# Process the attention chunks in a new order, with the 276-column chunk first, and adapt the table slots, job draining, projection order and layer 3 row loading

A Trainium2 kernel in Tile, reviewed for correctness before it was run.

## The reference

~~~python
import numpy as np
import jax
import jax.numpy as jnp
def _softmax(x, axis=-1):
    return jax.nn.softmax(x, axis=axis)
def _gelu(x):
    return jax.nn.gelu(x, approximate=True)
def _silu(x):
    return jax.nn.silu(x)
def _sigmoid(x):
    return jax.nn.sigmoid(x)
def _layernorm(x, axis=-1, eps=1e-5):
    m = jnp.mean(x, axis=axis, keepdims=True)
    v = jnp.var(x, axis=axis, keepdims=True)
    return (x - m) / jnp.sqrt(v + eps)
def _scatter_add(tgt, idx, src, axis=0):
    return tgt.at[idx].add(src)
def _segment_sum(src, seg, n):
    return jax.ops.segment_sum(src, seg, n)
kernel_name = 'mk_adj_resnorm_d4_adj_512_45ee3c'
def setup_inputs(seed: int = 0):
    np.random.seed(seed)
    _w = jnp.asarray
    def _rec_inputs():
        import jax
        import jax.numpy as jnp
        _gk = jax.random.key(seed)
        x = 4.136e-05 + 0.9999 * jax.random.normal(jax.random.fold_in(_gk, 1), (2708, 512), jnp.float32)
        _a = jax.random.bernoulli(jax.random.fold_in(_gk, 2), 0.00295421, (2708, 2708))
        _a = jnp.logical_or(_a, jnp.swapaxes(_a, -1, -2))
        _af = _a.astype(jnp.float32)
        adj = _af
        return x, adj
    x, adj = _rec_inputs()
    def _L0_gnn_setup():
        import jax, jax.numpy as jnp
        import numpy as np
        N = 16384
        D_IN = 512
        D_OUT = 512
        AVG_DEG = 32.0
        key = jax.random.key(seed)
        k1, k2, k3, k4 = jax.random.split(key, 4)
        p = AVG_DEG / N
        adjacency = (jax.random.uniform(k1, (N, N)) < p).astype(jnp.float32)
        adjacency = jnp.maximum(adjacency, adjacency.T)
        node_degree = jnp.sum(adjacency, axis=1, keepdims=True) + 1.0
        x = jax.random.normal(k2, (N, D_IN), dtype=jnp.float32)
        W = jax.random.normal(k3, (D_IN, D_OUT), dtype=jnp.float32) * (1.0 / np.sqrt(D_IN))
        b = jax.random.normal(k4, (D_OUT,), dtype=jnp.float32) * 0.01
        return {'x': x, 'adjacency': adjacency, 'node_degree': node_degree, 'W': W, 'b': b}
    _L0_gnn_all = _L0_gnn_setup()
    _L0_gnn_in = {k: v for k, v in _L0_gnn_all.items() if k in ('W', 'b', )}
    del _L0_gnn_all
    def _L1_gnn_setup():
        import jax, jax.numpy as jnp
        import numpy as np
        EPS = 1e-08
        key = jax.random.key(seed)
        k1, k2, k3, k4 = jax.random.split(key, 4)
        N, IN, OUT = (8192, 512, 512)
        x = jax.random.normal(k1, (N, IN), dtype=jnp.float32)
        adj = jax.random.uniform(k2, (N, N), dtype=jnp.float32)
        W = jax.random.normal(k3, (OUT, IN), dtype=jnp.float32) * (1.0 / np.sqrt(IN))
        b = jax.random.normal(k4, (OUT,), dtype=jnp.float32) * 0.01
        return {'x': x, 'adj': adj, 'W': W, 'b': b}
    _L1_gnn_all = _L1_gnn_setup()
    _L1_gnn_in = {k: v for k, v in _L1_gnn_all.items() if k in ('W', 'b', )}
    del _L1_gnn_all
    def _L2_gnn_setup():
        import jax, jax.numpy as jnp
        import numpy as np
        N = 8192
        D = 512
        L = 2
        NEG_SLOPE = 0.01
        def _gat_layer(x, W, adj):
            proj = x @ W
            Wh, Ws = jnp.split(proj, 2, axis=-1)
            scores = Wh @ Ws.T
            a = jax.nn.softmax(scores, axis=-1) * adj
            out = a @ Wh
            out = out + x
            return jax.nn.leaky_relu(out, NEG_SLOPE)
        key = jax.random.key(seed)
        k1, k2, k3 = jax.random.split(key, 3)
        inputs = jax.random.normal(k1, (N, D), dtype=jnp.float32)
        adj = jax.random.randint(k2, (N, N), 0, 2).astype(jnp.float32)
        W_stack = jax.random.normal(k3, (L, D, 2 * D), dtype=jnp.float32) * (1.0 / np.sqrt(D))
        return {'inputs': inputs, 'adj': adj, 'W_stack': W_stack}
    _L2_gnn_all = _L2_gnn_setup()
    _L2_gnn_in = {k: v for k, v in _L2_gnn_all.items() if k in ('W_stack', )}
    del _L2_gnn_all
    def _L3_gnn_setup():
        import jax, jax.numpy as jnp
        import numpy as np
        N = 8192
        D_IN = 512
        HEADS = 8
        DPH = 512 // HEADS
        EDGE_P = 0.01
        key = jax.random.key(seed)
        k1, k2, k3 = jax.random.split(key, 3)
        H = jax.random.normal(k1, (N, D_IN), dtype=jnp.float32)
        adj = (jax.random.uniform(k2, (N, N)) < EDGE_P).astype(jnp.float32)
        limit = float(np.sqrt(6.0 / (D_IN + DPH)))
        W = jax.random.uniform(k3, (HEADS, D_IN, DPH), jnp.float32, -limit, limit)
        b = jnp.zeros((HEADS, DPH), jnp.float32)
        return {'H': H, 'adj': adj, 'W': W, 'b': b}
    _L3_gnn_all = _L3_gnn_setup()
    _L3_gnn_in = {k: v for k, v in _L3_gnn_all.items() if k in ('W', 'b', )}
    del _L3_gnn_all
    return {
        "x": x,
        "adj": adj,
        "L0_gnn_W": _L0_gnn_in["W"],
        "L0_gnn_b": _L0_gnn_in["b"],
        "L1_gnn_W": _L1_gnn_in["W"],
        "L1_gnn_b": _L1_gnn_in["b"],
        "L2_gnn_W_stack": _L2_gnn_in["W_stack"],
        "L3_gnn_W": _L3_gnn_in["W"],
        "L3_gnn_b": _L3_gnn_in["b"],
    }
def reference(x, adj, L0_gnn_W, L0_gnn_b, L1_gnn_W, L1_gnn_b, L2_gnn_W_stack, L3_gnn_W, L3_gnn_b):
    import jax
    import jax.numpy as jnp
    def _L0_gnn_ref(x, adjacency, node_degree, W, b):
        import jax, jax.numpy as jnp
        import numpy as np
        N = 16384
        D_IN = 512
        D_OUT = 512
        AVG_DEG = 32.0
        n = adjacency.shape[0]
        a_hat = adjacency + jnp.eye(n, dtype=adjacency.dtype)
        dinv = jax.lax.rsqrt(node_degree)
        a_norm = dinv * a_hat * dinv
        pooled = a_norm @ x + x
        return jax.nn.relu(pooled @ W + b)
    def _L1_gnn_ref(x, adj, W, b):
        import jax, jax.numpy as jnp
        import numpy as np
        EPS = 1e-08
        deg = adj.sum(axis=1)
        dis = (deg + EPS) ** (-0.5)
        a_norm = dis[:, None] * adj * dis[None, :]
        h = a_norm @ x
        return h @ W.T + b
    def _L2_gnn_ref(inputs, adj, W_stack):
        import jax, jax.numpy as jnp
        import numpy as np
        N = 8192
        D = 512
        L = 2
        NEG_SLOPE = 0.01
        def _gat_layer(x, W, adj):
            proj = x @ W
            Wh, Ws = jnp.split(proj, 2, axis=-1)
            scores = Wh @ Ws.T
            a = jax.nn.softmax(scores, axis=-1) * adj
            out = a @ Wh
            out = out + x
            return jax.nn.leaky_relu(out, NEG_SLOPE)
        x = inputs
        for l in range(W_stack.shape[0]):
            x = _gat_layer(x, W_stack[l], adj)
        return x
    def _L3_gnn_ref(H, adj, W, b):
        import jax, jax.numpy as jnp
        import numpy as np
        N = 8192
        D_IN = 512
        HEADS = 8
        DPH = 512 // HEADS
        EDGE_P = 0.01
        H_ = jnp.einsum('nd,hde->hne', H, W)
        out = jnp.einsum('nm,hme->hne', adj, H_) + b[:, None, :]
        return jnp.transpose(out, (1, 0, 2)).reshape(H.shape[0], HEADS * DPH)
    deg = jnp.maximum((adj != 0).astype(jnp.float32).sum(-1), 1.0)
    x = _layernorm(x + _L0_gnn_ref(x, adj, deg[..., None], L0_gnn_W, L0_gnn_b), axis=-1)
    x = _layernorm(x + _L1_gnn_ref(x, adj, L1_gnn_W, L1_gnn_b), axis=-1)
    x = _layernorm(x + _L2_gnn_ref(x, adj, L2_gnn_W_stack), axis=-1)
    x = _layernorm(x + _L3_gnn_ref(x, adj, L3_gnn_W, L3_gnn_b), axis=-1)
    return x
~~~

## The kernel before

This version passed the check below.

Parts that the change does not touch are left out, as marked.

~~~python
from contextlib import ExitStack
import concourse.bass as bass
import concourse.tile as tile
from concourse import mybir
from concourse.masks import make_identity
from concourse._compat import with_exitstack
FP = mybir.dt.float32
FR = mybir.dt.float32r
BF = mybir.dt.bfloat16
I32 = mybir.dt.int32
U8 = mybir.dt.uint8
AF = mybir.ActivationFunctionType
ALU = mybir.AluOpType
AX = mybir.AxisListType
PSUM = bass.MemoryType.PSUM
DRAM = bass.MemoryType.DRAM
P = 128
N = 2708
D = 512
NB = 22
NP = NB * P
DC = D // P
BANK = 512
CH = [(0, 512), (512, 512), (1024, 512), (1536, 512), (2048, 384), (2432, 276)]
GROUPS = [(0, 4), (4, 8), (8, 12), (12, 16), (16, 19), (19, 22)]
GW = 256
NG = NP // GW
SW = 452
SCHUNKS = [(c, min(SW, N - c)) for c in range(0, N, SW)]
QUARTERS, QW = 4, P // 4
ONLY, REST = 2, 4
LISTS = QUARTERS * ONLY + REST
PAD = 16
PAIR = D + 2 * P
FAR = 4096
PAGES, WIDES = 82, 11
TWO = 3
LN_EPS = 1e-5
DEG_EPS = 1e-8
SLOPE = 0.01
def rows_of(i):
    return min(P, N - i * P)
class Ordered:
    def __init__(self, tc):
        self.tc, self.last = tc, {}
        for name in ("tensor", "vector", "scalar", "gpsimd", "sync"):
            setattr(self, name, OrderedEngine(self, getattr(tc.nc, name)))
class OrderedEngine:
    def __init__(self, owner, engine):
        self.owner, self.engine = owner, engine
    def __getattr__(self, name):
        call = getattr(self.engine, name)
        def issue(*args, **kw):
            ins = call(*args, **kw)
            engine, last = ins.ins.engine, self.owner.last
            if engine in last:
                self.owner.tc.add_manual_dep(
                    ins.ins,
                    last[engine],
                    mybir.DependencyInfo(
                        mybir.DependencyClass.NoSync, mybir.DependencyReason.DATA
                    ),
                    reason="order of issue",
                )
            last[engine] = ins.ins.name
            return ins
        return issue
class Kernel:
    def __init__(self, ctx, tc, x_in, x_t, adj, adj_t, w0, b0, w1, b1, w2, w2_t, w3, b3, out):
# ... lines 70 to 75 left out
        const = ctx.enter_context(tc.tile_pool(name="const", bufs=1))
        self.small = ctx.enter_context(tc.tile_pool(name="small", bufs=4))
        scratch = ctx.enter_context(tc.tile_pool(name="scratch", bufs=1, space=DRAM))
        tile_ = lambda name, shape, dt: const.tile(shape, dt, tag=name, name=name)
# ... lines 80 to 93 left out
        self.saved = [
            [scratch.tile([P, D], FP, tag=f"x{s}_{i}", name=f"x{s}_{i}") for i in range(NB)]
            for s in range(3)
        ]
        self.between = [
            scratch.tile([P, D], FP, tag=f"y_{i}", name=f"y_{i}") for i in range(NB)
        ]
        self.masks = [
            scratch.tile([P, NB, w], U8, tag=f"mask{k}", name=f"mask{k}")
            for k, (_, w) in enumerate(CH)
        ]
        self.turned = [
            [
                scratch.tile([P, DC, w], FP, tag=f"t{s}_{k}", name=f"t{s}_{k}")
# ... lines 108 to 138 left out
    def load_w(self, pool, src, width, name, bufs=1):
        w = pool.tile([P, DC, width], FP, tag="w", name=name, bufs=bufs)
        self.nc.gpsimd.dma_start(w, src.rearrange("(c p) f -> p c f", p=P))
        return w
    def rsqrt(self, dst, src, eps, nc=None):
        nc = nc or self.nc
        p, n = dst.shape
        v = self.small.tile([P, 4], FP, tag="rs_v", name="rs_v")[:p, :n]
        y = self.small.tile([P, 4], FP, tag="rs_y", name="rs_y")[:p, :n]
        t = self.small.tile([P, 4], FP, tag="rs_t", name="rs_t")[:p, :n]
# ... lines 149 to 155 left out
    def layernorm(self, dst, r, nc=None):
        nc = nc or self.nc
        p = r.shape[0]
        st = self.small.tile([P, 6], FP, tag="ln_st", name="ln_st")[:p]
        mv = self.small.tile([P, 2], FP, tag="ln_mv", name="ln_mv")[:p]
        rstd = self.small.tile([P, 1], FP, tag="ln_r", name="ln_r")[:p]
# ... lines 162 to 165 left out
    def transposed(self, pool, src, name):
        ps = pool.tile([P, DC, P], FP, tag="tr", name=f"tr_{name}")
# ... lines 168 to 170 left out
    def times_w(self, pool, src, w, lo, name):
        ps = pool.tile([P, D], FP, tag="mm", name=f"mm_{name}")
# ... lines 173 to 177 left out
    def attention(self, before, after):
        nc, tc, small = self.nc, self.tc, self.small
        with ExitStack() as ctx:
            pool = lambda name, bufs, **kw: ctx.enter_context(
                tc.tile_pool(name=name, bufs=bufs, **kw)
# ... lines 183 to 187 left out
            x = [gat.tile([P, D], FP, tag=f"x{i}", name=f"x{i}") for i in range(NB)]
            z = [gat.tile([P, D], FP, tag=f"z{i}", name=f"z{i}") for i in range(NB)]
            for i in range(NB):
                nc.gpsimd.dma_start(x[i], before[i])
            wst = gat.tile([P, DC, N], FP, tag="wst", name="wst")
            smat = [gat.tile([P, NP], FP, tag=f"s{k}", name=f"s{k}") for k in range(2)]
            for s in smat:
                nc.gpsimd.memset(s[:, N:], 0.0)
            def scores(i):
                s = smat[i % 2]
                mx = small.tile([P, len(SCHUNKS)], FP, tag="mx", name=f"mx{i}")
                ps = self.transposed(ps_tr, z[i], f"wh{i}")
                wht = turned.tile([P, DC, P], FP, tag="t", name=f"wht{i}")
                nc.vector.tensor_copy(wht, ps)
                for k, (c0, cw) in enumerate(SCHUNKS):
                    sp = ps_mm.tile([P, D], FP, tag="mm", name=f"sp{i}_{k}")
# ... lines 204 to 221 left out
            def softmax(i, mx):
                s = smat[i % 2]
                nmax = small.tile([P, 1], FP, tag="nmax", name=f"nmax{i}")
                den = small.tile([P, 1], FP, tag="den", name=f"den{i}")
                rden = small.tile([P, 1], FP, tag="rden", name=f"rden{i}")
# ... lines 227 to 229 left out
                for c0, cw in SCHUNKS:
                    a = adjp.tile([P, SW], FP, tag="a", name=f"gat_a{i}_{c0}")
# ... lines 232 to 234 left out
            def weigh(i):
                s = smat[i % 2]
                acc = ps_acc.tile([P, D], FP, tag="acc", name=f"acc2_{i}")
                groups = [list(range(c, min(c + 4, NB))) for c in range(0, NB, 4)]
                def turn_group(k):
                    ps = ps_tr.tile([P, 4, P], FP, tag="tr", name=f"etr{i}_{k}")
                    et = etp.tile([P, 4, P], FP, tag="et", name=f"et{i}_{k}")
# ... lines 242 to 258 left out
            def finish(i, acc, rden, last):
                r = rows.tile([P, D], FP, tag="row", name=f"r2_{i}")
# ... lines 261 to 264 left out
                first = rows.tile([P, D], FP, tag="before", name=f"xb{i}", bufs=2)
# ... lines 266 to 270 left out
            for layer in range(2):
                w = self.load_w(wpool, self.w2[layer], 2 * D, f"w_2{layer}")
                for i in range(NB):
                    ps = self.transposed(ps_tr, x[i], f"x{i}")
                    xt = turned.tile([P, DC, P], FP, tag="t", name=f"xt{i}")
                    nc.scalar.copy(xt, ps)
                    ws = rows.tile([P, D], FP, tag="row", name=f"ws{i}")
# ... lines 278 to 291 left out
    def general(self):
        nc, tc, small = self.nc, self.tc, self.small
        ones, ones_b, rdeg, dis = self.ones[:, 0:1], self.ones_b[:, 0:1], self.rdeg, self.dis
        def layer(number, source, weights, scale, bias, epilogue):
            with ExitStack() as ctx:
                pool = lambda name, bufs, **kw: ctx.enter_context(
                    tc.tile_pool(name=name, bufs=bufs, **kw)
# ... lines 299 to 304 left out
                bt = zp.tile([P, D], FP, tag="bias", name=f"g_b{number}")
                nc.gpsimd.dma_start(bt, bias.partition_broadcast(P))
                x = [zp.tile([P, D], FP, tag=f"x{i}", name=f"g_x{i}") for i in range(NB)]
                z = [zp.tile([P, D], FP, tag=f"z{i}", name=f"g_z{i}") for i in range(NB)]
                for i in range(NB):
                    nc.gpsimd.dma_start(x[i], source[i])
                for i in range(NB):
                    xt = turned.tile([P, DC, P], FP, tag="t", name=f"g_xt{i}")
# ... lines 313 to 318 left out
                def count(g, at):
                    some = ap.tile([P, NB, GW], BF, tag="some", name=f"some{g}", bufs=1)
                    part = ap.tile([P, GW], FP, tag="part", name=f"part{g}")
# ... lines 322 to 325 left out
                    def rest():
                        for j in range(GW // P):
                            i = g * (GW // P) + j
                            ps = ps_mm.tile([P, 2], FP, tag="mm", name=f"deg{i}")
# ... lines 330 to 340 left out
                            deg = small.tile([P, 2], FP, tag="deg", name=f"deg_sb{i}")
# ... lines 342 to 346 left out
                for g in range(NG):
                    at = ap.tile([P, NB, GW], FP, tag="at", name=f"g_at{number}_{g}")
# ... lines 349 to 353 left out
                    for j in range(GW // P):
                        i = g * (GW // P) + j
                        acc = ps_acc.tile([P, D], FP, tag="acc", name=f"g_acc{number}_{i}")
# ... lines 357 to 366 left out
                        r = rows.tile([P, D], FP, tag="row", name=f"g_r{number}_{i}")
                        o = rows.tile([P, D], FP, tag="o", name=f"g_o{number}_{i}")
# ... lines 369 to 389 left out
        layer(1, self.saved[0], self.w1, dis, self.b1, end1)
        self.attention(self.saved[1], self.saved[2])
        layer(3, self.saved[2], self.w3, None, self.b3, end3)
    def other_weights(self):
        nc = self.nc
        with self.tc.tile_pool(name="ps_bad", bufs=1, space=PSUM) as ps_bad:
            total = self.small.tile([P, 1], FP, tag="bad_sum", name="bad_sum")
            nc.vector.tensor_reduce(total, self.bad, AX.X, ALU.add)
            ps = ps_bad.tile([P, 1], FP, tag="bad", name="bad_ps")
            nc.tensor.matmul(ps, self.ones, total, start=True, stop=True)
            flag = self.small.tile([P, 1], I32, tag="flag", name="flag")
            nc.vector.tensor_scalar_min(flag, ps, 1.0)
        return nc.values_load(flag[0:1, 0:1])
def blocks_of(k):
    c0, cw = CH[k]
    return [(c0 // P + q, q * P, min(P, cw - q * P)) for q in range(-(-cw // P))]
# ... lines 406 to 412 left out
class Layer:
    def __init__(self, number, source, weights, bias):
        self.number, self.source, self.weights, self.bias = number, source, weights, bias
        self.hi, self.lo = [None] * NB, [None] * NB
        self.rows = [None] * NB
        self.acc, self.ht, self.done, self.part = {}, {}, {}, {}
        self.mv = {}
        self.begun = {}
        self.loaded = set()
class Run:
    def __init__(self, *layers):
        self.layers, self.before, self.phase = layers, None, 0
        self.seq = [
            (ly, k, g) for ly in layers for k in range(len(CH)) for g in range(len(GROUPS))
        ]
class Fast:
    def __init__(self, kernel):
        self.k, self.tc = kernel, kernel.tc
        self.nc = Ordered(kernel.tc)
    def page(self, name, dtype=FP, shape=(P, BANK)):
        return self.pages.tile(list(shape), dtype, tag="page", name=name)
    def wide(self, name, shape=(P, D + P)):
        return self.wides.tile(list(shape), FP, tag="wide", name=name)
    def bank(self, half, name, shape=(P, BANK)):
        return self.banks[half % 2].tile(list(shape), FP, tag="bank", name=name)
    def run(self):
        kernel, nc = self.k, self.nc
        with ExitStack() as ctx:
            pool = lambda name, bufs, **kw: ctx.enter_context(
                self.tc.tile_pool(name=name, bufs=bufs, reuse_waits="tile", **kw)
# ... lines 443 to 448 left out
            l1 = Layer(1, kernel.saved[0], kernel.w1, kernel.b1)
            l3 = Layer(3, kernel.saved[2], kernel.w3, kernel.b3)
            self.attention = attention = Attention(self)
            self.jobs, self.due, self.other, self.beats = [], None, 1, 0
            run = Run(l0, l1)
            for t in range(len(run.seq)):
                self.step(run, t)
            attention.project(attention.layers[0], 0)
            for g in range(3):
                self.ends(run, g)
                if g == 1:
                    attention.project(attention.layers[0], 1)
            run = Run(l3)
            run.seq = [(l3, k, g) for k in range(TWO) for g in range(4)]
            run.seq += [(l3, k, g) for g in (4, 5) for k in range(2)]
            run.seq += [(l3, k, g) for k in range(2, TWO) for g in (4, 5)]
            run.seq += [(l3, k, g) for k in range(TWO, len(CH)) for g in range(len(GROUPS))]
            attention.run(self.early(run))
            for j in range(*GROUPS[5]):
                l3.rows[j] = attention.made[j]
            for t in range(4 * TWO, len(run.seq)):
                self.step(run, t)
            ly, k = run.before
            parts = self.project(ly, k)
            for some in (parts[:-1], parts[-1:]):
                made = []
                for i, n, ps in some:
                    made.append((i, n, self.combine(ly, k, len(made), i, n, ps)))
                self.finish(ly, k, made)
    def work(self, engine):
        while self.jobs:
# ... lines 480 to 484 left out
            self.due = next(job, None)
            if self.due is not None:
                return
            self.jobs.pop(0)
    def beat(self):
        self.beats += 1
        if self.beats % 3 != 1:
            self.work(("DVE", "", "PE")[self.beats % 3])
    def packed(self, k):
        while self.jobs and self.jobs[0][0] <= k:
            self.work("PE")
            self.work("DVE")
    def early(self, run):
# ... lines 498 to 504 left out
        for t in range(4 * TWO):
# ... lines 506 to 508 left out
            if t < 2:
                self.attention.need(GROUPS[t + 2][1] - 1)
            self.load(*seq[t + 2])
            if t == 4:
                self.load_weights(ly)
            if t == 4 * TWO - 1:
                self.attention.need(GROUPS[4][1] - 1)
                for j in range(*GROUPS[4]):
                    ly.rows[j] = self.attention.made[j]
            self.prepare(*seq[t + 1])
            if g == 3:
                ly.begun[k] = []
            for n, j in enumerate(range(*GROUPS[g])):
                if t == 0:
                    self.multiply(ly, k, g, [j])
                else:
                    self.multiply(ly, k, g, ds=[n])
                if g == 3:
                    b = self.page(f"begun{k}_{n}")
                    self.nc.scalar.copy(b[:, : CH[k][1]], ly.acc[k][n][:, : CH[k][1]])
                    ly.begun[k].append(b)
                self.attention.advance(2 * cost(CH[k][1]))
                yield True
    def statistics(self, mv, q, r, n):
        nc = self.nc
        st = self.small.tile([P, 6], FP, tag="st", name="st")
        nc.vector.bn_stats(st[:n], r[:n])
        nc.vector.bn_aggr(mv[:n, q, :], st[:n])
    def means(self, few):
        mv = self.small.tile([P, DC, 2], FP, tag="mv", name="mv")
# ... lines 539 to 544 left out
    def normalizing(self, mv, rows):
        nc, small = self.nc, self.small
        m = len(rows)
        y = small.tile([P, DC], FP, tag="y", name="y")[:, :m]
# ... lines 549 to 565 left out
    def rsqrt(self, dst, src, eps):
        nc, small = self.nc, self.small
        p, n = dst.shape
        y = small.tile([P, DC], FP, tag="rs_y", name="rs_y")[:p, :n]
        t = small.tile([P, DC], FP, tag="rs_t", name="rs_t")[:p, :n]
        v = small.tile([P, DC], FP, tag="rs_v", name="rs_v")[:p, :n]
# ... lines 572 to 579 left out
    def turn(self, rows, k, half, name, dst, queue):
        nc, cw = self.nc, CH[k][1]
        for c in range(DC):
            ps = self.bank(half, f"tr_{name}_{c}")
            for q, (r, n) in enumerate(rows):
                nc.tensor.transpose(
                    ps[:, q * P : q * P + n], r[:n, bass.ts(c, P)], self.k.ident[:n, :n]
# ... lines 587 to 616 left out
    def fold(self, ly, x, s):
# ... lines 618 to 621 left out
        if ly.number == 1:
            t = self.small.tile([P, 1], FP, tag="dis_f", name="dis_f")
# ... lines 624 to 627 left out
    def load(self, ly, k, g):
# ... lines 629 to 631 left out
        ly.loaded.add((k, g))
        js = range(*GROUPS[g])
        if ly.number == 0:
            tiles = []
            for j in js:
                if k == 0:
                    self.load_rows(ly, j)
                at = self.wide(f"at{ly.number}_{k}_{j}")
                tiles.append(at)
                if j < NB - 1:
                    self.nc.sync.dma_start(
                        at[:, :cw], self.k.adj_t[bass.ts(j, P), c0 : c0 + cw]
                    )
                    continue
                few = self.k.adj_t[j * P : j * P + QW, c0 : c0 + cw]
                for d in range(DC):
                    self.nc.sync.dma_start(at[d * QW : (d + 1) * QW, :cw], few)
            ly.done["at", k, g] = tiles
        else:
            self.load_bytes(ly, k, g)
        if k == 0 and ly.number == 3 and g < 4:
            for j in range(*GROUPS[g]):
                self.load_rows(ly, j)
        if ly.number == 0 and g == (2 if k else 4):
            xt = [self.page(f"xt{k}_{c}") for c in range(DC)]
            for c in range(DC):
                self.nc.gpsimd.dma_start(xt[c][:, :cw], self.k.x_t[:, c, c0 : c0 + cw])
            ly.done["xt", k] = xt
    def load_bytes(self, ly, k, g):
        if ("bytes", k, g) in ly.loaded:
            return
        ly.loaded.add(("bytes", k, g))
        (j0, j1), cw = GROUPS[g], CH[k][1]
        at = self.page(f"at{ly.number}_{k}_{g}", U8, (P, DC, cw))
        self.nc.sync.dma_start(at[:, : j1 - j0, :], self.k.masks[k][:, j0:j1, :])
        ly.done["bytes", k, g] = at
        ly.done["at", k, g] = [at[:, q, :] for q in range(j1 - j0)]
    def prepare(self, ly, k, g, between=None, late=False):
        nc, (c0, cw) = self.nc, CH[k]
        ats = ly.done.pop(("at", k, g), None)
        if ats is None:
            return
        ms = []
        for j, at in zip(range(*GROUPS[g]), ats):
            if k == 0:
                self.halve(ly, j)
            m = self.page(f"m{ly.number}_{k}_{j}", FR)
            nc.scalar.copy(m[:, :cw], at[:, :cw])
            ms.append(m)
            if between:
                between()
                between = None
        ly.done["m", k, g] = ms
        if ly.number == 0:
            self.examining = self.examine(ly, k, g, ats)
# ... lines 687 to 690 left out
        if ly.number == 1:
            at = ly.done.pop(("bytes", k, g))
            if late:
                return lambda: self.note(k, g, at)
            self.note(k, g, at)
    def note(self, k, g, at):
        (c0, cw), (j0, j1) = CH[k], GROUPS[g]
        feeds = self.k.feeds.rearrange("p i q j -> p j (i q)")
        i0, full = c0 // QW, cw // QW
        sets = [(j0, j1, P)] if j1 < NB else [(j0, j1 - 1, P), (j1 - 1, j1, QW)]
        for q0, q1, n in ((0, full, QW), (full, -(-cw // QW), cw % QW)):
            for a, b, rows in sets if q0 < q1 else ():
                v = at[:rows, a - j0 : b - j0, q0 * QW : q0 * QW + (q1 - q0) * n]
                self.nc.vector.tensor_reduce(
                    feeds[:rows, a:b, i0 + q0 : i0 + q1],
# ... lines 706 to 712 left out
    def examine(self, ly, k, g, ats):
        nc, cw = self.nc, CH[k][1]
        b0 = GROUPS[g][0]
        if g == 0:
            ly.part[k] = self.page(f"part{k}", BF, (P, 2, BANK))
        odd = self.page(f"odd{k}_{g}", BF)
        for q in range(0, len(ats), 2):
            some = self.page(f"some{k}_{g}_{q}", BF, (P, 2, BANK))
            m = min(2, len(ats) - q)
            for h in range(m):
                at = ats[q + h][:, :cw]
                n = k * NB + b0 + q + h
                nc.scalar.copy(some[:, h, :cw], at)
                nc.vector.scalar_tensor_tensor(
                    odd[:, :cw],
# ... lines 728 to 783 left out
    def degree_ends(self, ly, k):
# ... lines 785 to 800 left out
        cnt = self.small.tile([P, DC], FP, tag="cnt", name=f"cnt_sb{k}")[:, :n]
# ... lines 802 to 1003 left out
    def index(self, k):
        nc, kernel = self.nc, self.k
        i0, n, nq = CH[k][0] // P, len(blocks_of(k)), QUARTERS
        tile_ = lambda tag, shape, dt: self.lists.tile(shape, dt, tag=tag, name=f"{tag}{k}")
# ... lines 1008 to 1018 left out
        def ranks(name, f, up):
# ... lines 1020 to 1022 left out
            return ps
        def over_quarters(to, a, b, f):
            nc.vector.tensor_add(a, f[:, :, 0, :], f[:, :, 1, :])
            nc.vector.tensor_add(b, f[:, :, 2, :], f[:, :, 3, :])
# ... lines 1027 to 1073 left out
        def examine():
            top = tile_("top", [P, n], FP)
            nc.vector.tensor_reduce(top, place_r, AX.X, ALU.max)
            for q, (i, _, _) in enumerate(blocks_of(k)):
                room = sum(t >= nq * ONLY for ts in lists_of(i) for t in ts) * P
                nc.vector.tensor_scalar(
# ... lines 1080 to 1115 left out
    def one_hot(self, s, row, which):
# ... lines 1117 to 1128 left out
        tile_ = lambda tag, w: self.lists.tile([P, NB, w], BF, tag=tag, name=f"{tag}{s}", bufs=2)
# ... lines 1130 to 1133 left out
            which.unsqueeze(2).to_broadcast([P, NB, LISTS]),
            ALU.is_equal,
        )
        nc.vector.tensor_scalar_mul(both[:, :, :LISTS], hit, kernel.node[:, 0:1])
        nc.vector.tensor_mul(
            both[:, :, LISTS:], hit, kernel.block.unsqueeze(2).to_broadcast([P, NB, LISTS])
        )
        return rows, both
class Chunk:
    def __init__(self, ly, k):
        self.ly, self.k, self.cw = ly, k, CH[k][1]
        self.name = f"{ly.number}_{k}"
        self.blocks = blocks_of(k)
        self.s, self.masks, self.ends = {}, {}, []
        self.softened = 0
        self.fetched, self.rden = [], None
        self.x, self.first = {}, {}
        self.mv = None
        self.to_weigh = []
        for q, (i, _, _) in enumerate(self.blocks):
            ts = lists_of(i)
            self.to_weigh += [(q, t, t is ts[0], t is ts[-1]) for t in ts]
        self.to_fetch = [(q, t) for q, ts, _, _ in self.to_weigh for t in ts]
        self.first_fetch = self.to_fetch[0]
class AttentionLayer:
    def __init__(self, number, pairs):
        self.number, self.pairs = number, pairs
        self.w, self.mixed, self.xt, self.wst = [], [], {}, {}
class Attention:
    AHEAD = WIDES - 1
    def __init__(self, fast):
# ... lines 1165 to 1167 left out
        self.scratch = self.k.ctx.enter_context(
            tc.tile_pool(name="pairs", bufs=1, space=DRAM)
        )
        self.pairs = [
            [
                self.scratch.tile([NP, 2 * PAIR + D], FP, tag=f"p{a}{b}", name=f"pairs{a}{b}")
# ... lines 1174 to 1177 left out
        self.mixed = self.scratch.tile([DC, P, D], FP, tag="mixed", name="mixed")
        self.layers = [AttentionLayer(a, self.pairs[a]) for a in range(2)]
        self.clock, self.fetch_free, self.pending = 0.0, 0.0, []
    def blank(self):
        t, n = self.page("blank"), NP - N
        self.nc.gpsimd.memset(t, 0.0)
        for pairs in (p for ly in self.pairs for p in ly):
            self.nc.sync.dma_start(
                pairs[N:, : 2 * PAIR + D].rearrange("j (r d) -> j r d", d=D),
                t[:n, :].unsqueeze(1).to_broadcast([n, (2 * PAIR + D) // D, D]),
            )
    def begin(self, step):
        if step == 0:
            self.load_w(self.layers[0])
        else:
            self.load_xt(self.layers[0], step - 1)
            if step == 2:
                self.load_xt(self.layers[0], 2)
    def mix(self, a):
        nc = self.nc
# ... lines 1198 to 1203 left out
        def end(m):
# ... lines 1205 to 1208 left out
            else:
                self.layers[a].mixed.append(t)
        for e in range(DC):
            for c, m in [(e, m) for m in range(DC)] if a == 0 else [(c, e) for c in range(DC)]:
# ... lines 1213 to 1221 left out
    def load_w(self, ly):
        for c in range(DC):
# ... lines 1224 to 1226 left out
            if ly.number == 0:
                t = self.page(f"mixed_{c}")
                self.nc.sync.dma_start(t, self.mixed[c])
                ly.mixed.append(t)
    def load_xt(self, ly, k):
        if k >= len(CH) or k in ly.xt:
            return
# ... lines 1234 to 1331 left out
    def shift_rows(self, ch):
        nc = self.nc
        ps = self.bank(1, f"tr_top{ch.name}", (P, DC, P))
        for q, (_, lo, n) in enumerate(ch.blocks):
            nc.tensor.transpose(ps[:n, q, :], ch.top[:, lo : lo + n], self.k.ident)
        mx = self.f.small.tile([P, DC], FP, tag="mx", name=f"mx{ch.name}")
# ... lines 1338 to 1344 left out
    def parts(self, ch):
        full = ch.cw // P
        return [p for p in ((0, full, P), (full, len(ch.blocks), ch.cw % P)) if p[0] < p[1]]
    def shift_columns(self, ch):
        nc = self.nc
        ps = self.bank(1, f"tr_mx{ch.name}")
        for q, (_, lo, n) in enumerate(ch.blocks):
            nc.tensor.transpose(ps[:, lo : lo + n], ch.wide[:n, q, :], self.k.ident[:n, :n])
        ch.shift = self.page(f"shift{ch.name}")
        nc.scalar.copy(ch.shift[:, : ch.cw], ps[:, : ch.cw])
    def load_masks(self, ch):
        for j0, j1 in GROUPS:
            a = self.page(f"a{ch.name}_{j0}", U8, (P, DC, ch.cw))
            self.nc.sync.dma_start(a[:, : j1 - j0, :], self.k.masks[ch.k][:, j0:j1, :])
            for j in range(j0, j1):
                ch.masks[j] = a[:, j - j0, :]
    def soften(self, ch):
        nc, v, cw = self.nc, ch.softened, ch.cw
        ch.softened += 1
        if v < NB:
            if v == 0 and ch.k >= 2:
                assert not self.chunks[ch.k - 2].to_fetch
            n = rows_of(v)
            s = ch.s[v][:n, :cw]
            nc.vector.tensor_sub(s, s, ch.shift[:n, :cw])
            nc.scalar.activation(s, s, AF.Exp)
        j = v - 1
        if j < 0:
            return
        n = rows_of(j)
        s = ch.s[j][:n, :cw]
        if j == 0:
            ch.sum = self.page(f"sum{ch.name}")
            nc.vector.tensor_copy(ch.sum[:, :cw], s)
        else:
            nc.vector.tensor_add(ch.sum[:n, :cw], ch.sum[:n, :cw], s)
        nc.vector.tensor_mul(s, s, ch.masks.pop(j)[:n, :cw])
        to = ch.ly.pairs[ch.k % 2][j * P : j * P + n, :]
        if cw == BANK:
            nc.sync.dma_start(
                to[:, : 2 * PAIR].rearrange("j (r x) -> j r x", x=PAIR)[:, :, D:],
                ch.s[j][:n, :].rearrange("j (r x) -> j r x", x=2 * P),
            )
            return
        for r in range(2):
            w = min(2 * P, cw - r * 2 * P)
            nc.sync.dma_start(
                to[:, r * PAIR + D : r * PAIR + D + w],
                ch.s[j][:n, r * 2 * P : r * 2 * P + w],
            )
    def divisor(self, ch):
        nc = self.nc
        ps = self.bank(1, f"den{ch.name}", (P, DC))
        for q, (_, lo, w) in enumerate(ch.blocks):
            nc.tensor.matmul(
                ps[:w, q : q + 1],
# ... lines 1401 to 1405 left out
        ch.rden = self.f.small.tile([P, DC], FP, tag="rden", name=f"rden{ch.name}")
        for q0, q1, w in self.parts(ch):
            nc.vector.reciprocal(ch.rden[:w, q0:q1], ps[:w, q0:q1])
    def fetch(self, ch):
        q, t = ch.to_fetch.pop(0)
        g = self.f.wide(f"g{ch.name}_{q}_{t}")
        i, _, w = ch.blocks[q]
        if q not in ch.x:
            ch.x[q] = self.page(f"xr{ch.name}_{q}")
            given = self.k.saved[1] if ch.ly.number == 0 else self.k.between
            self.nc.sync.dma_start(ch.x[q][:w], given[i][:w])
            if ch.ly.number == 1:
                ch.first[q] = self.page(f"x1{ch.name}_{q}")
                self.nc.sync.dma_start(ch.first[q][:w], self.k.saved[1][i][:w])
        h = t // ONLY if t < QUARTERS * ONLY else (QUARTERS - 1, 0)[q % 2]
        first, width = (D + P + h * QW, D + P - h * QW) if q % 2 else (0, D + (h + 1) * QW)
        self.nc.gpsimd.indirect_dma_start(
            out=g[:, :width],
            out_offset=None,
            in_=ch.ly.pairs[ch.k % 2][:, :],
            in_offset=bass.IndirectOffsetOnAxis(ap=self.k.givers[:, i, t : t + 1], axis=0),
            element_offset=(q // 2) * PAIR + first,
        )
        begin = max(self.fetch_free, self.clock + (16 if (q, t) == ch.first_fetch else 0))
        self.fetch_free = begin + 1.15
        ch.fetched.append((g, self.fetch_free + 6))
    def fetch_ahead(self):
        count = sum(len(c.fetched) for c in self.chunks)
        for c in self.chunks:
            while c.to_fetch:
                if c.softened <= NB or count >= self.AHEAD:
                    return
# ... lines 1438 to 1446 left out
    def weigh(self, wait=False):
        nc = self.nc
        self.fetch_ahead()
        ch = next((c for c in self.chunks if c.to_weigh), None)
        if ch is None:
            return False
        q, ts, first, last = ch.to_weigh[0]
        if len(ch.fetched) < len(ts):
            return False
        if ch.fetched[len(ts) - 1][1] > self.clock and not wait:
            return False
        ch.to_weigh.pop(0)
        if ch.rden is None:
            self.divisor(ch)
        w = ch.blocks[q][2]
        gs = [ch.fetched.pop(0)[0] for _ in ts]
        if first:
            ch.acc = self.bank(1, f"acc{ch.name}_{q}")
        for h, g in enumerate(gs):
            lo, m = (0, w) if len(gs) == 1 else (h * QW, QW)
            e, z = (0, P - lo) if q % 2 else (D + lo, 0)
            nc.tensor.matmul(
# ... lines 1469 to 1471 left out
                start=first,
                stop=last,
            )
        self.advance(cost(D) if len(gs) == 1 else 1.1)
        if last:
            a = (ch, q, ch.acc, ch.x.pop(q), ch.first.pop(q, None))
            self.later(1.5, lambda: self.end(*a))
        self.fetch_ahead()
        return True
    def end(self, ch, q, acc, x, first):
        nc, (i, _, w) = self.nc, ch.blocks[q]
        nc.vector.scalar_tensor_tensor(
            x[:w], acc[:w], ch.rden[:w, q : q + 1], x[:w], ALU.mult, ALU.add
# ... lines 1485 to 1489 left out
        if ch.ly.number == 1:
# ... lines 1491 to 1494 left out
            ch.ends.append((r, w))
            if q == len(ch.blocks) - 1:
                self.later(2, lambda: self.normalize(ch))
            return
        nc.sync.dma_start(self.k.between[i], r)
        ch.ends.append((r, w))
        if q == len(ch.blocks) - 1:
            self.later(
                8,
# ... lines 1504 to 1507 left out
    def normalize(self, ch):
        work = self.f.normalizing(ch.mv, [(r, r, w) for r, w in ch.ends])
        next(work)
        def rest():
            for _ in work:
                pass
            for (i, _, _), (r, _) in zip(ch.blocks, ch.ends):
                self.nc.sync.dma_start(self.k.saved[2][i], r)
                self.made[i] = r
        self.later(4, rest)
    def run(self, next_layer):
        f = self.f
        f.other = 1
        chunks = [[Chunk(ly, k) for k in range(len(CH))] for ly in self.layers]
        for k in range(2, len(CH)):
            self.load_xt(self.layers[0], k)
            self.load_xt(self.layers[0], k + 1)
            if k == len(CH) - 1:
                self.load_moving(chunks[0][0])
            for _ in self.project_steps(self.layers[0], k):
                f.beat()
        for ly in self.layers:
            fill = self.second(chunks[1][0]) if ly.number == 0 else next_layer
            self.layer(ly, chunks[ly.number], fill)
    def layer(self, ly, chunks, fill):
        f = self.f
        self.chunks, self.made = chunks, {}
        for k, ch in enumerate(chunks):
            old = chunks[k - 1] if k else None
            js = [0, 1, 2, NB - 1, *range(3, NB - 1)]
            for n, j in enumerate(js):
                if old and n == 0:
                    self.load_masks(old)
                if old and n >= 3:
                    if n == 3 and k >= 3:
                        while chunks[k - 3].to_weigh:
                            self.weigh(True)
                    for _ in range(1 + n % 2):
                        if old.softened <= NB:
                            self.soften(old)
                self.scores(ch, j)
                f.beat()
                if n == 14 and k:
                    f.packed(k - 1)
                if n == 4 and k + 1 < len(chunks):
                    self.load_moving(chunks[k + 1])
                if k + 1 == len(chunks) and n in ((5, 11, 19) if ly.number == 0 else (5, 11)):
                    next(fill)
                if old and n == 0:
                    self.greatest(old, js[-1])
                if n:
                    self.greatest(ch, js[n - 1])
                for _ in range(3):
                    if not self.weigh():
                        break
                if old and n == 1:
                    self.shift_rows(old)
                if old and n == 2:
                    self.shift_columns(old)
        last = chunks[-1]
        self.load_masks(last)
        self.greatest(last, js[-1])
        self.until(self.clock + 3, fill)
        self.shift_rows(last)
        if ly.number == 1:
            next(fill)
        self.until(self.clock + 3, fill)
        self.shift_columns(last)
        done = self.clock + (2 if ly.number == 0 else 4)
        while last.softened <= NB:
            self.soften(last)
            done += 1.4
            self.until(done, fill)
        while any(c.to_weigh for c in chunks):
            if not self.weigh() and not next(fill, False):
                assert self.weigh(True)
        while self.pending:
            if not next(fill, False):
                self.pending.pop(0)[1]()
        for _ in fill:
            pass
    def need(self, i):
        while i not in self.made:
            if not self.weigh(True):
                self.pending.pop(0)[1]()
    def until(self, clock, fill):
        while self.clock < clock:
            if not self.weigh() and not next(fill, False):
                return
    def second(self, first):
        ly = self.layers[1]
        mixing = self.mix(1)
        next(mixing)
        yield True
        self.load_w(ly)
        yield True
        self.load_xt(ly, 0)
        yield True
        yield from mixing
        for k in range(len(CH)):
            if k + 1 == len(CH) - 1:
                while self.pending:
                    self.pending.pop(0)[1]()
                self.load_moving(first)
            if k + 1 < len(CH):
                self.load_xt(ly, k + 1)
            yield from self.project_steps(ly, k)
@with_exitstack
def kernel_body(
    ctx: ExitStack,
    tc: tile.TileContext,
    x_in: bass.AP,
    x_t: bass.AP,
    adj: bass.AP,
    adj_t: bass.AP,
# ... lines 1623 to 1638 left out
):
# ... lines 1640 to 1660 left out
    for name, a in given.items():
        a = np.ascontiguousarray(a)
        arrays[f"in_{name}"] = a
        args.append(
            nc.dram_tensor(
# ... lines 1666 to 1668 left out
    args.append(nc.dram_tensor("out", (N, D), FP, kind="ExternalOutput").ap())
# ... lines 1670 to 1674 left out
~~~

## The change

The attention phase used to end on the narrow 276-column chunk. The new `ORDER` runs that chunk first and the 384-column chunk last. `Chunk` separates its position `at` from its column chunk `k`, and the two DRAM pair tables alternate by position through `slot`. The second layer's projection follows the same order, and layer 3 reloads rows 19 to 21 from `saved[2]` because their chunk now finishes early.

~~~diff
--- before.py
+++ after.py
@@ -21,8 +21,9 @@
 NP = NB * P
 DC = D // P
 BANK = 512
 CH = [(0, 512), (512, 512), (1024, 512), (1536, 512), (2048, 384), (2432, 276)]
+ORDER = (5, 0, 1, 2, 3, 4)
 GROUPS = [(0, 4), (4, 8), (8, 12), (12, 16), (16, 19), (19, 22)]
 GW = 256
 NG = NP // GW
 SW = 452
@@ -463,10 +464,8 @@
             run.seq += [(l3, k, g) for g in (4, 5) for k in range(2)]
             run.seq += [(l3, k, g) for k in range(2, TWO) for g in (4, 5)]
             run.seq += [(l3, k, g) for k in range(TWO, len(CH)) for g in range(len(GROUPS))]
             attention.run(self.early(run))
-            for j in range(*GROUPS[5]):
-                l3.rows[j] = attention.made[j]
             for t in range(4 * TWO, len(run.seq)):
                 self.step(run, t)
             ly, k = run.before
             parts = self.project(ly, k)
@@ -648,9 +647,9 @@
                     self.nc.sync.dma_start(at[d * QW : (d + 1) * QW, :cw], few)
             ly.done["at", k, g] = tiles
         else:
             self.load_bytes(ly, k, g)
-        if k == 0 and ly.number == 3 and g < 4:
+        if k == 0 and ly.number == 3 and g != 4:
             for j in range(*GROUPS[g]):
                 self.load_rows(ly, j)
         if ly.number == 0 and g == (2 if k else 4):
             xt = [self.page(f"xt{k}_{c}") for c in range(DC)]
@@ -1139,12 +1138,13 @@
             both[:, :, LISTS:], hit, kernel.block.unsqueeze(2).to_broadcast([P, NB, LISTS])
         )
         return rows, both
 class Chunk:
-    def __init__(self, ly, k):
-        self.ly, self.k, self.cw = ly, k, CH[k][1]
-        self.name = f"{ly.number}_{k}"
-        self.blocks = blocks_of(k)
+    def __init__(self, ly, at):
+        self.ly, self.at, self.k = ly, at, ORDER[at]
+        self.cw, self.slot = CH[self.k][1], at % 2
+        self.name = f"{ly.number}_{self.k}"
+        self.blocks = blocks_of(self.k)
         self.s, self.masks, self.ends = {}, {}, []
         self.softened = 0
         self.fetched, self.rden = [], None
         self.x, self.first = {}, {}
@@ -1361,10 +1361,10 @@
     def soften(self, ch):
         nc, v, cw = self.nc, ch.softened, ch.cw
         ch.softened += 1
         if v < NB:
-            if v == 0 and ch.k >= 2:
-                assert not self.chunks[ch.k - 2].to_fetch
+            if v == 0 and ch.at >= 2:
+                assert not self.chunks[ch.at - 2].to_fetch
             n = rows_of(v)
             s = ch.s[v][:n, :cw]
             nc.vector.tensor_sub(s, s, ch.shift[:n, :cw])
             nc.scalar.activation(s, s, AF.Exp)
@@ -1378,9 +1378,9 @@
             nc.vector.tensor_copy(ch.sum[:, :cw], s)
         else:
             nc.vector.tensor_add(ch.sum[:n, :cw], ch.sum[:n, :cw], s)
         nc.vector.tensor_mul(s, s, ch.masks.pop(j)[:n, :cw])
-        to = ch.ly.pairs[ch.k % 2][j * P : j * P + n, :]
+        to = ch.ly.pairs[ch.slot][j * P : j * P + n, :]
         if cw == BANK:
             nc.sync.dma_start(
                 to[:, : 2 * PAIR].rearrange("j (r x) -> j r x", x=PAIR)[:, :, D:],
                 ch.s[j][:n, :].rearrange("j (r x) -> j r x", x=2 * P),
@@ -1421,9 +1421,9 @@
         first, width = (D + P + h * QW, D + P - h * QW) if q % 2 else (0, D + (h + 1) * QW)
         self.nc.gpsimd.indirect_dma_start(
             out=g[:, :width],
             out_offset=None,
-            in_=ch.ly.pairs[ch.k % 2][:, :],
+            in_=ch.ly.pairs[ch.slot][:, :],
             in_offset=bass.IndirectOffsetOnAxis(ap=self.k.givers[:, i, t : t + 1], axis=0),
             element_offset=(q // 2) * PAIR + first,
         )
         begin = max(self.fetch_free, self.clock + (16 if (q, t) == ch.first_fetch else 0))
@@ -1517,9 +1517,9 @@
         self.later(4, rest)
     def run(self, next_layer):
         f = self.f
         f.other = 1
-        chunks = [[Chunk(ly, k) for k in range(len(CH))] for ly in self.layers]
+        chunks = [[Chunk(ly, at) for at in range(len(CH))] for ly in self.layers]
         for k in range(2, len(CH)):
             self.load_xt(self.layers[0], k)
             self.load_xt(self.layers[0], k + 1)
             if k == len(CH) - 1:
@@ -1547,9 +1547,9 @@
                             self.soften(old)
                 self.scores(ch, j)
                 f.beat()
                 if n == 14 and k:
-                    f.packed(k - 1)
+                    f.packed(old.k)
                 if n == 4 and k + 1 < len(chunks):
                     self.load_moving(chunks[k + 1])
                 if k + 1 == len(chunks) and n in ((5, 11, 19) if ly.number == 0 else (5, 11)):
                     next(fill)
@@ -1575,9 +1575,9 @@
         self.shift_columns(last)
         done = self.clock + (2 if ly.number == 0 else 4)
         while last.softened <= NB:
             self.soften(last)
-            done += 1.4
+            done += 0.4 + last.cw / 276
             self.until(done, fill)
         while any(c.to_weigh for c in chunks):
             if not self.weigh() and not next(fill, False):
                 assert self.weigh(True)
@@ -1600,18 +1600,18 @@
         next(mixing)
         yield True
         self.load_w(ly)
         yield True
-        self.load_xt(ly, 0)
+        self.load_xt(ly, ORDER[0])
         yield True
         yield from mixing
-        for k in range(len(CH)):
-            if k + 1 == len(CH) - 1:
+        for at, k in enumerate(ORDER):
+            if at + 1 == len(CH) - 1:
                 while self.pending:
                     self.pending.pop(0)[1]()
                 self.load_moving(first)
-            if k + 1 < len(CH):
-                self.load_xt(ly, k + 1)
+            if at + 1 < len(CH):
+                self.load_xt(ly, ORDER[at + 1])
             yield from self.project_steps(ly, k)
 @with_exitstack
 def kernel_body(
     ctx: ExitStack,
~~~

## The check

The check is the build for the chip, then a run in the instruction-level simulator with its race detector on. The run must end, and the outputs must be finite and agree with the reference within bounds. The ways it can end:

A. it passes
B. a data race: two accesses to the same memory (SBUF, PSUM or DRAM) that nothing orders, a PSUM bank conflict among them
C. a semaphore race: a wait that different increments can meet, or an increment or clear that is not ordered with a wait and can change what the wait sees
D. deadlock or hang: instructions wait on each other for ever, whether the build finds the cycle, the simulator stops, or the run times out
E. NaN or inf turns up in an output or on the way
F. wrong values: finite, but they differ from the reference by more than the check allows
G. a read of memory that was never written or still holds another tile's data, or an access out of bounds
H. the build refuses the kernel: no space, an operand or instruction that the hardware rules do not allow, or a check of the builder such as low-precision accumulation
I. the chip stops the program with an error

## The review, before the run

**Pair tables in DRAM (least trusted).** Each row of `pairs[a][b]` holds Wh, 256 exponent columns, Wh, 256 exponent columns, Wh. With D = 512 and PAIR = 768, the second exponent field is columns 1280 to 1535. For a chunk narrower than 512, `soften` writes `w = min(2 * P, cw - r * 2 * P)` columns per field. For chunk 5 (cw = 276) that is 256 columns at r = 0 and only 20 at r = 1, columns 1280 to 1299.

`fetch` does not clip to 20. Chunk 5 has blocks 19, 20 and 21 at q = 0, 1, 2. For q = 2 the offset is `(q // 2) * PAIR + first` = 768 and the width is `D + (h + 1) * QW`. A quarter-0 list reads columns 768 to 1311. A rest list has h = 3 and reads up to 1407. So 12 to 108 columns past the written 20 are gathered for real source rows.

Before the change, chunk 5 used slot 5 % 2 = 1. Chunks 1 and 3 had already filled all 512 exponent columns there, so the excess columns were stale but finite. Now chunk 5 is `at` = 0 and is the first user of slot 0. Each attention layer has its own tables, so this happens in both layers.

`blank` zeroes only `pairs[N:, ...]`, the pad rows. The Wh projection is hidden, but it has no evident reason to touch exponent columns. The gather therefore reads DRAM that nothing wrote, which the simulator holds as NaN. If block 21 uses the four-quarter form, `lo, m = (h * QW, QW)` also feeds columns 20 to 31 into a matmul. `acc[:w]` hides those rows from the result, so the fault would be the read itself rather than wrong values.

**Other narrow chunk.** Chunk 4 (cw = 384) writes 128 columns at r = 1, and its q = 2 reads exactly up to 128. Slot 1 has also been filled by then. Safe.

**Slot reuse.** `to` and `in_` both use `ch.slot`. The assertion on `self.chunks[ch.at - 2].to_fetch` checks the previous user of that slot. Consistent.

**Index jobs.** `f.packed(old.k)` at `at` = 1 becomes `packed(5)` and drains every job in one burst. That precedes chunk 5's first fetch, because softening reaches 23 steps at n = 17. It costs time but is correct.

**Moving operand.** `load_moving(chunks[0][0])` now loads chunk 5 before layer 0's `project_steps(…, 5)`. With the mixed weights the moving side should be raw transposed x, saved earlier. The body is hidden; probably safe.

**Second layer's loads.** `load_xt(ly, ORDER[at + 1])` needs layer 0's chunk finished in program order. At about 0.85 µs per 512-column matmul, fill before the last chunk's load drops from about 123 to 113 µs. Roughly 80 µs is used before that chunk is weighed. Safe, and pending work is drained first.

**`need(18)` in `early`.** It now waits on the last chunk. If it ran before softening ended, `weigh(True)` would return False and `pending.pop(0)` could meet an empty list. It sits after 44 multiply yields, while softening ends after roughly 17 to 30. Safe by estimate. `need(15)` finds chunk 3 already softened.

**Layer 3 rows.** `g != 4` loads rows 19 to 21 at (0, 5), after `normalize` has stored them to `saved[2]`. Rows 16 to 18 still come from `made`. Safe.

**Pages and banks.** A page is one slot whatever the chunk width. The new tail has one more block in its next-to-last chunk, adding about three pages. Three fewer `made` rows stay live. Exhausting 82 pages is possible but unlikely. `acc` use is unchanged.

**Numerics.** Each query column has its own softmax, so reordering chunks does not change the mathematics.

A 0.20, B 0.03, C 0.01, D 0.06, E 0.28, F 0.03, G 0.36, H 0.02, I 0.01

Forecast: G

## The result

The version produced NaN or inf.

~~~text
NonfiniteError: pairs00_202 has 5184 nan elements, 6.328125% of the runs that the gather moves
~~~

## The repair

A later version passed the same check. Against the failing version:

~~~diff
--- before.py
+++ after.py
@@ -935,18 +935,20 @@
         if t == 0:
             for _ in mixing:
                 pass
     def step(self, run, t):
         ly, k, g = run.seq[t]
         self.other = (k + 1) % 2
         self.before_products(run, t)
         if ly.number == 0 and (k, g) == (1, 0):
             self.attention.blank()
+        if ly.number == 1 and (k, g) == (1, 2):
+            self.attention.blank_rest()
         if ly.number == 1 and k == len(CH) - 1 and g in (2, 3, 4):
             self.attention.begin(g - 2)
         self.multiply(ly, k, g)
         if g == len(GROUPS) - 1 and k in ly.begun:
             self.evict(ly, k)
         wide = CH[k][1] == BANK
         if run.before and run.phase in ((1, 3, 4, 5) if wide else (1, 5)):
             self.work("PE")
         if run.before:
@@ -1180,18 +1182,31 @@
         self.clock, self.fetch_free, self.pending = 0.0, 0.0, []
     def blank(self):
         t, n = self.page("blank"), NP - N
         self.nc.gpsimd.memset(t, 0.0)
         for pairs in (p for ly in self.pairs for p in ly):
             self.nc.sync.dma_start(
                 pairs[N:, : 2 * PAIR + D].rearrange("j (r d) -> j r d", d=D),
                 t[:n, :].unsqueeze(1).to_broadcast([n, (2 * PAIR + D) // D, D]),
             )
+    def blank_rest(self):
+        t, cw = self.page("blank_r"), CH[ORDER[0]][1]
+        self.nc.gpsimd.memset(t, 0.0)
+        at, w = PAIR + D + cw - 2 * P, 4 * P - cw
+        for ly in self.pairs:
+            for j in range(0, NB - 1, 7):
+                rows = ly[0][j * P : min(j + 7, NB - 1) * P, at : at + w]
+                self.nc.sync.dma_start(
+                    rows.rearrange("(j p) d -> p j d", p=P),
+                    t[:, :w].unsqueeze(1).to_broadcast([P, rows.shape[0] // P, w]),
+                )
+            few = N - (NB - 1) * P
+            self.nc.sync.dma_start(ly[0][N - few : N, at : at + w], t[:few, :w])
     def begin(self, step):
         if step == 0:
             self.load_w(self.layers[0])
         else:
             self.load_xt(self.layers[0], step - 1)
             if step == 2:
                 self.load_xt(self.layers[0], 2)
     def mix(self, a):
         nc = self.nc
~~~

## Which parts matter

Each of these was run through the same check:

- only the part of the repair at lines 1189 to 1189 (from `def begin(self, step):`) of the failing version: produced NaN or inf, as before

## Why

**The fault.** Each row of a pair table holds Wh, 256 exponent columns, Wh, 256 exponent columns, Wh. With `D` = 512 and `PAIR` = 768, the second exponent field is columns 1280 to 1535. For a chunk narrower than 512, `soften` writes only `w = min(2 * P, cw - r * 2 * P)` columns per field. Chunk 5 has `cw` = 276, so its second field receives 20 columns, 1280 to 1299.

`fetch` does not narrow its run to match. For q = 2, `element_offset` is `(q // 2) * PAIR + first` = 768 and the width is `D + (h + 1) * QW`. With h = 3 that is 640 elements, columns 768 to 1407. The last 108 of them, 1300 to 1407, lie outside what chunk 5 wrote.

**Why the change exposes it.** With the old `pairs[ch.k % 2]`, chunk 5 used slot 1 after chunks 1 and 3, whose 512 columns had filled both fields. The surplus columns were stale but finite. `ORDER = (5, 0, 1, 2, 3, 4)` with `self.slot = at % 2` makes chunk 5 the first user of slot 0. `blank` zeroes only the pad rows, `pairs[N:, ...]`, so in the real rows columns 1300 to 1535 still hold the simulator's NaN.

**The message.** 5184 is 6.328125 % of 81920, and 81920 = 128 × 640: one gather of 128 rows with h = 3. Then 5184 = 48 × 108, so 48 gathered rows carry 108 NaN elements each. The other 80 presumably name zeroed pad rows. The name `pairs00` is layer 0, slot 0, as `name=f"pairs{a}{b}"` gives it.

**The repair.** `blank_rest` computes `at` = 768 + 512 + 276 − 256 = 1300 and `w` = 512 − 276 = 236, so it zeroes columns 1300 to 1535. Its loop covers rows 0 to 2687 in three pieces of seven blocks. The `few` = 20 rows cover 2688 to 2707, and `blank` already covers the pad rows. It writes `ly[0]`, slot 0, for both layers. Layer 1's table has the same hole by the same code, though the run stopped at layer 0.

Both hunks are needed. The method definition alone left the NaN in place, because nothing called it. The call in `step`, at layer 1, (k, g) = (1, 2), runs it before attention starts. The call alone was not run and would have no method to call.

The repair does not narrow the over-wide gather; it gives every surplus element a defined value of zero. It is more than hiding a message, since what chunk 5 gathers in this order no longer depends on what the DRAM scratch held before. Clipping the run to the columns the chunk wrote could be another remedy (not run); the matmul in `weigh` would then have to read none of the columns left out of the tile.

The changes to the `packed` and `load_xt` arguments, to `done` and to the layer 3 row loading have nothing to do with this. The repair leaves them as they are, and the version passes.

**Not settled.** `lists_of` is left out, so whether the failing list is a rest list or the fourth quarter's list cannot be read off. Real rows in a quarter with no nodes would be odd, which favours a rest list. The operands of the matmul in `weigh` are also left out, so whether any NaN reached `acc` is not shown; the check objected to the gather first.

## On a chip

On a chip the gather would move whatever bytes the DRAM scratch held, and harm to the output is unlikely. Each stationary column feeds only its own output row, as the Trainium skill's "TensorE: Matmul & The Clock Gate" implies with `lhsT.T @ rhs`, and `end` keeps only `acc[:w]` with w = 20. This rests on that page and the visible code; the matmul's operand lines are left out and no chip run is shown.

## The review in hindsight

The review found the cause and chose another letter. Its step "So 12 to 108 columns past the written 20 are gathered for real source rows" agrees with the message at its upper end: 108 elements in each of 48 rows of a 640-wide run. The deciding work was asking which chunk had filled slot 0 before chunk 5, and noting that `blank` covers only `pairs[N:, ...]`.

The step "so the fault would be the read itself rather than wrong values" held: the message names the gather's source table. What went wrong is the letter drawn from it, which took for granted that the simulator would refuse the read as one of unwritten memory. Two sentences earlier the review had already said that unwritten DRAM is something "which the simulator holds as NaN". The access is in bounds, and the check counted NaN elements in the runs that `indirect_dma_start` moves, so the first visible sign is NaN on the way, which is E. The argument about `acc[:w]` bears on the output only; it does not keep NaN out of the gathered tile. E was given 0.28 against 0.36 for G.

## What to carry to other kernels

When work items of different sizes share buffers and their order changes, find the new first user of each buffer and compare what it writes with what its reader fetches. A fixed-width read may have been covered only by a larger item that ran earlier in the same slot. Here the 276-column chunk had relied on 512-column chunks to fill its surplus columns, and the later version that passed zeroed them explicitly. A bulk copy of memory that was never written can show up as NaN in the moved data, even when the surplus may never reach a kept output row.
